# A change to a kernel

A Trainium2 kernel in raw Bass. Each change is traced through the code before it is run; then its result is given, and at the end why.

## The inputs

The reference program's inputs, by name, type and shape:

~~~text
x: float32 [4, 256, 256]
ctx_512: float32 [4, 256, 64]
L0_attn_cos: float32 [512, 16]
L0_attn_sin: float32 [512, 16]
L0_attn_Wq: float32 [256, 256]
L0_attn_Wk: float32 [256, 256]
L0_attn_Wv: float32 [256, 256]
L0_attn_Wo: float32 [256, 256]
L0_xattn_W0: float32 [8, 64, 32]
L0_xattn_a_self0: float32 [8, 32]
L0_xattn_a_neigh0: float32 [8, 32]
L0_xattn_b0: float32 [8, 32]
L0_xattn_W1: float32 [8, 256, 32]
L0_xattn_a_self1: float32 [8, 32]
L0_xattn_a_neigh1: float32 [8, 32]
L0_xattn_b1: float32 [8, 32]
L0_ffn_w1: float32 [682, 256]
L0_ffn_w3: float32 [682, 256]
L0_ffn_w2: float32 [256, 682]
L1_attn_Wq: float32 [256, 256]
L1_attn_Wk: float32 [256, 256]
L1_attn_Wv: float32 [256, 256]
L1_attn_Wo: float32 [256, 256]
L1_xattn_Wq: float32 [2048, 256]
L1_xattn_w_kc_q: float32 [16, 128, 192]
L1_xattn_w_kc_kv: float32 [16, 128, 64]
L1_xattn_W_qr: float32 [16, 192, 64]
L1_xattn_W_kr: float32 [16, 64, 64]
L1_xattn_Wo: float32 [256, 2048]
L1_ffn_gate_kernel: float32 [256, 8]
L1_ffn_wi_0: float32 [8, 256, 256]
L1_ffn_wi_1: float32 [8, 256, 256]
L1_ffn_wo: float32 [8, 256, 256]
~~~

## The kernel

This version passes the check below. Parts that the changes do not touch are left out, as marked.

~~~python
from contextlib import ExitStack
import numpy as np
import concourse.bass as bass
from concourse import mybir
F32 = mybir.dt.float32
F32R = mybir.dt.float32r
BF16 = mybir.dt.bfloat16
U32 = mybir.dt.uint32
ALU = mybir.AluOpType
ACT = mybir.ActivationFunctionType
AX = mybir.AxisListType
P = 128
B, S, D = 4, 256, 256
NPAIR = 2
TILES = B * S // P
TPP = TILES // NPAIR
PT = TPP * P
CTX = 64
GH, GO = 8, 32
HID = 682
HC = 6
HP = HC * P
AH, AD = 16, 16
MH, MK, MCQ, MR = 16, 128, 192, 64
QCH = MCQ // 2
NE = 8
# ... lines 27 to 32 stand in the diff
                  wd_qkv, wd_o, m_q, m_kcq, m_qr, m_kr, m_kckv, m_o, gate_w, moe, c_ident, c_block,
                  c_tri, c_rope, c_mrope, c_sel, c_iota, out):
    ctx = ExitStack()
    with ctx:
        def sb(name, shape, dt=F32):
            return ctx.enter_context(nc.sbuf_tensor(name, shape, dt))
        def sem(name):
            return ctx.enter_context(nc.semaphore(name))
        def over(*regions):
# ... lines 42 to 46 left out
        def carve(region, at, *dims, rows=P):
# ... lines 48 to 51 left out
            elif len(dims) == 3:
# ... lines 53 to 66 left out
        block_mask = sb("block_mask", [P, P + GH])
        rope = sb("rope", [P, 2, 2, 2, AD])
        mrope = sb("mrope", [P, 2, 2, CTX])
        sel_r = sb("sel_r", [TR, GH, P], F32R)
# ... lines 71 to 75 left out
        GF = GH * GO + GH
        GW = GF + TR
# ... lines 78 to 89 left out
        MW = sb("MW", [P, 6144])
        mq, mkcq = carve(MW, 0, 8, D), carve(MW, 2048, 2, 8, P, rows=QCH)
        mqr, mkr = carve(MW, 4096, 8, MCQ, rows=MR), carve(MW, 5632, 8, MR, rows=MR)
        raw = [carve(MW, a, b) for a, b in ((0, 2 * HP), (2 * HP, 2 * HP), (4 * HP, HC * D))]
        mkckv, mo = carve(MW, 0, MH, CTX), carve(MW, 1024, MH, D)
        WC = sb("WC", [P, 2, MH * CTX])
        WE = sb("WE", [P, MH // 2, D])
        sel = WE[0:TR, 0:4, :].rearrange("p a (b n) -> p (a b) n", b=2)
# ... lines 98 to 102 left out
        NV = P + GH
# ... lines 104 to 116 left out
        ft = [carve(A1, 1024 * i, TPP, D) for i in range(2)]
        mask = [carve(A1, 2048 + 1024 * i, TPP, D) for i in range(2)]
        sneg = [carve(A1, 4096 + 32 * i, TPP, GH) for i in range(2)]
# ... lines 120 to 123 left out
        trow = [carve(R1, 512 * i, PT, rows=TR) for i in range(2)]
# ... lines 125 to 134 left out
        nmax_d = sb("nmax_d", [P, 4, 2])
        gm, silu_m = carve(A1, 0, 4, PT), carve(A1, 2048, 2, PT)
        logits, top8, top_i = carve(A1, 3072, TILES, NE), carve(A1, 3136, TILES, 8), carve(A1, 3200, TILES, 8)
        top_f = carve(A1, 3264, TILES, 8)
        gap, w_first, w_second = carve(A1, 3328, TILES), carve(A1, 3336, TILES), carve(A1, 3344, TILES)
        pick1, pick2 = carve(A1, 3352, TILES, NE), carve(A1, 3416, TILES, NE)
        combine = carve(A1, 3480, TILES, NE)
        rec_d = sb("rec_d", [P, D])
        fold_g, fold_b = carve(A0, 0, 2, 512, rows=QCH), carve(A0, 1024, 512)
# ... lines 144 to 150 stand in the diff
        consts_ready, casts_ready = sem("consts"), sem("casts")
        pool_link, dve_link = sem("pool_link"), sem("dve_link")
        y_ready, r_done, stats_ready, rstd_ready = sem("y_ready"), sem("r_done"), sem("stats"), sem("rstd_s")
        x_ready, xt_ps, xt_ready, xl_ready = sem("x_ready"), sem("xt_ps"), sem("xt_ready"), sem("xl_ready")
        q_ps, kv_ps, f_min, f_exp, f_done, v_done = (sem("a_" + n) for n in "q_ps kv_ps min exp feat v".split())
        kva_ps, kvm_done, nd_ps, a_tok_done, at_ps, at_done = (sem("a_" + n) for n in "kva_ps kvm nd_ps tok at_ps at".split())
        wg_done, ft_ps, ft_done, tr_ps, tr_done, trow_done, tb_ps = (
            sem("b_" + n) for n in "wg ft_ps ft tr_ps tr trow tb".split())
        b_tc, b_a2, b_lr, b_e, b_exp, b_rec, b_norm = (sem("b_" + n) for n in "tc a2 lr e exp rec norm".split())
        b_pt, b_evd, b_eva, b_av, b_m, b_em, b_h = (sem("b_" + n) for n in "pt evd eva av m em h".split())
        sum_ps, sums_done, abs_done, quant = (sem("c_" + n) for n in "sum_ps sums abs quant".split())
        h1_ps, c_silu, c_g, c_hi, c_lo = (sem("c_" + n) for n in "h_ps silu g hi lo".split())
        d_zero = sem("d_zero")
        qkv_ps, d_rope, d_v, rp_ps, d_qkt = (sem("d_" + n) for n in "qkv_ps rope v rp_ps qkt".split())
        d_t1, d_s, d_max, d_exp, d_pt, d_evd, d_eva, d_av, d_fin = (
            sem("d_" + n) for n in "t1 s max exp pt evd eva av fin".split())
        fo_g, fo_gs, fo_b, fo_bs, fo_c, fo_cs, fo_e, fo_es = (
            sem("fo_" + n) for n in "g gs b bs c cs e es".split())
        kvr_done, kvt_ps, kvt_done, qc_ps, qc_done = (sem("e_" + n) for n in "kvr kvt_ps kvt qc_ps qc".split())
        e_s, e_max, e_exp, e_norm, e_pt, e_evd, e_eva, e_av, e_ctx = (
            sem("e_" + n) for n in "s max exp norm pt evd eva av ctx".split())
        lg_ps, gap_done, gap_ready, gap_exp = (sem("f_" + n) for n in "lg_ps lg gap gap_exp".split())
        m_h, m_silu, m_g, m_y, m_acc = (sem("m_" + n) for n in "h silu g y acc".split())
# ... lines 174 to 179 left out
        def _(sp):
            def load(dst, src, what):
                sp.dma_start(dst, src).then_inc(ld[what], 16)
            load(XT[:, :, 0:PT], x_t[:, :, 0:PT], "xt0")
            load(WA[:, 0:2048], wa, "wa")
            load(XT[:, :, PT:2 * PT], x_t[:, :, PT:2 * PT], "xt1")
            load(block_mask[:], c_block, "block")
            load(ident[:], c_ident, "ident")
            load(X[:], x, "x")
            for src, dst, what in zip((ffn1, ffn3, ffn2), raw, ("ffn1", "ffn3", "ffn2")):
                load(dst, src, what)
            load(wg0[:, 0:GH * GO], gat_w0, "wg0")
            load(CT[:], ctx_t, "ctxt")
            load(a_bc, gat_a.partition_broadcast(P), "ga")
            load(wg1[:, :, 0:GH * GO], gat_w1, "wg1")
            load(sel[:], c_sel, "sel")
            load(gbias[:], gat_b, "gb")
            load(tri[:], c_tri, "tri")
            load(rope[:], c_rope, "rope")
            load(mrope[:], c_mrope, "mrope")
            load(KVR[:, :, 0, :], ctx_rows, "ctxr")
# ... lines 201 to 218 stand in the diff
            sp.wait_ge(fo_e, 4)
            for e in range(NE):
                if e >= 4:
                    sp.wait_ge(m_y, 2 * 2 * (e - 3))
                sp.dma_start(MW[:, (e % 4) * 1536:(e % 4 + 1) * 1536], moe[:, e, :]).then_inc(slot_ld[e % 4], 16)
            for p in range(NPAIR):
                sp.wait_ge(x_ready, 5 * TILES + TPP * (p + 1))
                sp.dma_start(out[:, TPP * p:TPP * (p + 1), :], X[:, TPP * p:TPP * (p + 1), :]).then_inc(stored, 16)
            sp.wait_ge(stored, 16 * NPAIR)
        @block.tensor
        def _(pe):
            freed = [()] * 8
            def claim(b, *freed_by):
                for s_, v_ in freed[b]:
                    pe.wait_ge(s_, v_)
                freed[b] = freed_by
                return bank[b]
            def transpose(dst, src):
                return pe.transpose(dst, src, ident[:])
            def norm_transposes(L, p):
                pe.wait_ge(x_ready, L * TILES + TPP * (p + 1))
                for c in range(2):
                    n = (2 * (L - 1) + p) * 2 + c
                    ps = claim(6 + c, (xl_ready, n + 1) if L == 1 else (xt_ready, n + 1))
# ... lines 243 to 245 left out
            def project_out(L, p, banks, lhs, rhs, chunks):
                for tt in range(TPP):
                    n = L * TILES + TPP * p + tt
                    if tt % 2 == 0:
                        ps = claim(banks[tt // 2], (r_done, n + 2))
# ... lines 251 to 254 left out
            def project_in(p):
                pe.wait_ge(ld[f"xt{p}"], 16)
                if p == 0:
                    pe.wait_ge(ld["wa"], 16)
                for oc in range(2):
                    ps = claim(oc, (f_done, 6 * p + oc + 1))
# ... lines 261 to 264 left out
                for tt in range(TPP):
                    ps = claim(2 + tt, (f_done, 6 * p + tt + 3), (v_done, TPP * p + tt + 1))
# ... lines 267 to 270 left out
            def linear_attention(p):
                for j in range(2):
                    ps = claim(6 + j, (kvm_done, 2 * p + j + 1))
# ... lines 274 to 281 left out
                for tt in range(TPP):
                    ps = claim(tt, (a_tok_done, TPP * p + tt + 1))
# ... lines 284 to 286 left out
                        last = pe.matmul(ps[:, c * NV:(c + 1) * NV], qf[p][:, c, tt * P:(tt + 1) * P],
                                         kvm[:, tt // 2, c, :], start=True, stop=True)
                    last.then_inc(nd_ps, 1)
            def linear_out(p):
                ps = [claim(4 + c, (at_done, 2 * p + c + 1)) for c in range(2)]
                for tt in range(TPP):
                    pe.wait_ge(a_tok_done, TPP * p + tt + 1)
                    for c in range(2):
                        last = transpose(ps[c][:, tt * P:(tt + 1) * P], a_tok[:, tt % 2, c * P:(c + 1) * P])
# ... lines 296 to 304 stand in the diff
                    pe.wait_ge(b_h, 4 * p + 4)
                    pe.wait_ge(wg_done, 2)
                nch = 1 if l == 0 else 2
                def weights(c, a, b):
# ... lines 309 to 321 stand in the diff
                last.then_inc(tr_ps, 1)
            def neighbour_rows(hh):
                lp, h = hh // GH, hh % GH
                if h == 0:
                    pe.wait_ge(trow_done, lp + 1)
                ps = claim(h % 2, (b_tc, hh + 1))
                pe.matmul(ps[:], sel_r[:, h, :], trow[lp % 2], start=True, stop=True).then_inc(tb_ps, 1)
            def gat_turn(n):
                pe.wait_ge(b_norm, n + 1)
                ps = claim(2 + n % 2, moved(b_evd, b_eva, n))
# ... lines 332 to 336 left out
            def gat_mix(n):
                lp, i = n // 16, n % 16
                h, j = i // 2, i % 2
                b_ = 4 + 2 * (h // 4) + j
                if h % 4 == 0:
                    claim(b_, (b_m, 4 * lp + 2 * (h // 4) + j + 1))
                wait_moved(pe, b_evd, b_eva, n)
                q = 32 * (h % 4)
                for mt in range(2):
                    last = pe.matmul(bank[b_][q:q + GO, 0:S], ft[lp % 2][:, 2 * j + mt, h * GO:(h + 1) * GO],
                                     ptb[:, n % 2, mt * S:(mt + 1) * S], start=(mt == 0), stop=(mt == 1))
                last.then_inc(b_av, 1)
            def gat_out(p):
                pe.wait_ge(b_h, 8 + 4 * p + 4)
                for tt in range(TPP):
                    n = TILES + TPP * p + tt
                    if tt % 2 == 0:
                        ps = claim(6 + tt // 2, (r_done, n + 2))
                    for c in range(2):
                        last = transpose(ps[:, (tt % 2) * D + c * P:(tt % 2) * D + (c + 1) * P],
# ... lines 357 to 363 stand in the diff
                for k in range(GN + 6):
                    if k % 2 == 0 and 2 <= k // 2 + 1 < GN // 2:
                        neighbour_rows(k // 2 + 1)
                    if 3 <= k < GN + 3:
# ... lines 368 to 377 stand in the diff
            def weight_sums():
                pe.wait_ge(abs_done, 3)
                ps = claim(5, (sums_done, 1))
                pe.matmul(ps[:, 0:3], ones[:], abs_sum[:], start=True, stop=True).then_inc(sum_ps, 1)
            def stage_c(p):
                pe.wait_ge(quant, 3)
                pe.wait_ge(xl_ready, 2 * (p + 1))
                for k in range(HC):
                    n = HC * p + k
                    for part, w in enumerate((w1t, w3t)):
                        ps = claim(2 * part + n % 2, (c_g, n + 1))
# ... lines 389 to 392 left out
                    norm_transposes(1, 1)
                    turn_context()
                for tt in range(TPP):
                    n = 2 * TILES + TPP * p + tt
                    if tt % 2 == 0:
                        ps = claim(4 + tt // 2, (r_done, n + 2))
                    for i, (k, g_) in enumerate((k, g_) for k in range(HC) for g_ in (hg_lo, hg_hi)):
                        if tt == 0:
                            pe.wait_ge(c_lo, HC * p + k + 1)
# ... lines 402 to 435 stand in the diff
                    ps = claim(q, (fo_es, q + 1))
                    for h in range(4 * q, 4 * q + 4):
                        last = pe.matmul(ps[64 * (h % 2):64 * (h % 2) + 64, (h // 2 % 2) * D:(h // 2 % 2 + 1) * D],
                                         mkckv[:, h, :], mo[:, h, :], start=True, stop=True)
                    last.then_inc(fo_e, 1)
            def stage_d(p):
                pe.wait_ge(ld["wd"], 32)
                pe.wait_ge(casts_ready, 1)
                pe.wait_ge(xt_ready, 4 + 2 * (p + 1))
                for tt in range(TPP):
                    n = TPP * p + tt
                    t = (TPP * p + tt) * P
                    ps, ps2 = claim(n % 2, (d_t1, n + 1)), claim(2 + n % 2, (d_v, n + 1))
# ... lines 449 to 459 left out
                def scores(i):
                    n, j, h = 32 * p + i, i // AH, i % AH
                    ps = claim(i % 3, (d_exp, n + 1))
# ... lines 463 to 470 left out
                def turn(i):
                    n = 32 * p + i
                    pe.wait_ge(d_exp, n + 1)
                    ps = claim(3 + i % 2, moved(d_evd, d_eva, n))
# ... lines 475 to 477 left out
                def mix(i):
                    n, j, h = 32 * p + i, i // AH, i % AH
                    g = 8 * p + 4 * j + h // 4
                    b_ = 5 + g % 2
                    if h % 4 == 0:
                        claim(b_, (d_fin, g + 1))
                    wait_moved(pe, d_evd, d_eva, n)
                    q = 32 * (h % 4)
                    for part in range(2):
                        for kt in range(2):
                            w = vp[:, 2 * j + kt, h * 32:(h + 1) * 32] if part == 0 else ones[:, 0:32]
                            last = pe.matmul(bank[b_][q:q + 32, part * S + kt * P:(part + 1) * S], w,
# ... lines 490 to 501 left out
            def turn_heads(p, tt):
                n = TPP * p + tt
                pe.wait_ge(d_rope, n + 1)
                for half in range(2):
                    ps = claim(4 + half, (d_qkt, 2 * n + half + 1))
# ... lines 507 to 509 left out
            def turn_context():
                pe.wait_ge(kvr_done, 1)
                for p in range(NPAIR):
                    ps = claim(6 + p, (kvt_done, p + 1))
# ... lines 514 to 517 left out
            def stage_e(p):
                pe.wait_ge(xt_ready, 8 + 2 * (p + 1))
                pe.wait_ge(fo_cs, 4)
                for m in range(8):
                    ps = claim(m % 4, (qc_done, 8 * p + m + 1))
                    for c in range(2):
                        last = pe.matmul(ps[:], WC[:, c, m * P:(m + 1) * P], XT[:, c, p * PT:(p + 1) * PT],
# ... lines 525 to 528 left out
                def scores(i):
                    n, j, h = 32 * p + i, i // MH, i % MH
                    ps = claim(i % 3, (e_exp, n + 1))
# ... lines 532 to 536 left out
                def turn(i):
                    n = 32 * p + i
                    pe.wait_ge(e_norm, n + 1)
                    ps = claim(3 + i % 2, moved(e_evd, e_eva, n))
# ... lines 541 to 545 left out
                def mix(i):
                    n, j, h = 32 * p + i, i // MH, i % MH
                    g = 8 * p + 4 * j + h // 4
                    b_ = 5 + g % 2
                    if h % 4 == 0:
                        claim(b_, (e_ctx, g + 1))
                    wait_moved(pe, e_evd, e_eva, n)
                    q = 64 * (h % 2)
                    for lt in range(2):
                        last = pe.matmul(bank[b_][q:q + 64, (h // 2 % 2) * S:(h // 2 % 2 + 1) * S],
# ... lines 556 to 568 left out
            def gate(p):
                pe.wait_ge(xt_ready, 12 + 2 * (p + 1))
                pe.wait_ge(ld["gate"], 16)
                ps = claim(4, (gap_done, p + 1))
# ... lines 573 to 578 left out
            def expert_in(e, p):
                pe.wait_ge(slot_ld[e % 4], 16 * (e // 4 + 1))
                slot = (e % 4) * 1536
                for mc in range(2):
                    n = (2 * e + p) * 2 + mc
                    for part in range(2):
                        w = carve(MW, slot + 512 * part, 2, D)
                        ps = claim(2 * part + n % 2, (m_g, n + 1))
# ... lines 587 to 590 left out
            def expert_out(e, p):
                g = 2 * e + p
                pe.wait_ge(m_g, 2 * g + 2)
                w = carve(MW, (e % 4) * 1536 + 1024, 2, D)
                for tp in range(2):
                    ps = claim(4 + 2 * (g % 2) + tp, (m_acc, TPP * g + 2 * tp + 2))
# ... lines 597 to 606 left out
            pe.wait_ge(ld["ident"], 16)
# ... lines 608 to 625 left out
            gate(0)
            expert_in(0, 0)
            norm_transposes(4, 1)
            gate(1)
# ... lines 630 to 635 left out
        def _(act):
            def copy(dst, src, scale=1.0):
                return act.activation(dst, src, ACT.Copy, scale=scale)
            def norm_moves(L, p):
                for c in range(2):
                    n = (2 * (L - 1) + p) * 2 + c
                    act.wait_ge(xt_ps, n + 1)
                    if L == 1:
                        copy(xh[p][:, c, :], bank[6 + c][:]).then_inc(xt_ready, 1)
                        continue
                    copy(XT[:, c, p * PT:(p + 1) * PT], bank[6 + c][:]).then_inc(xt_ready, 1)
            def stage_a(p):
                for i in range(6):
                    n = 6 * p + i
                    if i < TPP:
                        act.wait_ge(kv_ps, TPP * p + i + 1)
                        copy(vo[p][:, i, :, 0:P], bank[2 + i][:, D:2 * D].rearrange("p (c n) -> p c n", c=2))\
                            .then_inc(v_done, 1)
                    act.wait_ge(f_min, n + 1)
                    w = 512 if i < 2 else D
                    act.activation(fmin[:, n % 3, 0:w], fmin[:, n % 3, 0:w], ACT.Exp).then_inc(f_exp, 1)
            def linear_out(p):
# ... lines 658 to 674 stand in the diff
                    act.wait_ge(b_a2, 2 * hh - 2)
# ... lines 676 to 682 stand in the diff
                        neighbour_rows(k // 2 + 1)
                    if 1 <= k <= GN:
                        n = k - 1
                        act.wait_ge(b_e, n + 1)
                        if n >= 3:
                            act.wait_ge(b_pt, n - 2)
                        if n >= 4:
                            act.wait_ge(b_norm, n - 3)
                        for s in range(2):
                            last = act.activation(pb[:, n % 3, s * S:(s + 1) * S], eb[:, n % 2, s * S:(s + 1) * S],
                                                  ACT.Exp, bias=nmax_b[:, n % 4, s:s + 1], scale=-1.0,
                                                  accum_out=sum_b[:, n % 4, s:s + 1])
                        last.then_inc(b_exp, 1)
                    n = k - 4
                    if 0 <= n < GN and n % 2:
                        act.wait_ge(b_pt, n + 1)
# ... lines 699 to 724 stand in the diff
                    copy(WE[:, 2 * q:2 * q + 2, :], bank[q][:].rearrange("p (a n) -> p a n", a=2)).then_inc(fo_es, 1)
            def stage_c(p):
                if p:
                    act.wait_ge(y_ready, 2 * TILES + TPP)
                for k in range(HC + 1):
                    n = HC * p + k
                    if k < HC:
                        act.wait_ge(h1_ps, n + 1)
                        if n >= 2:
# ... lines 734 to 736 left out
                    if k:
                        act.wait_ge(c_g, n)
                        copy(hg_hi[:, k - 1, :], hg[:, (n - 1) % 2, :]).then_inc(c_hi, 1)
            def turn_context():
                for p in range(NPAIR):
                    act.wait_ge(kvt_ps, p + 1)
                    copy(KVT[:, p * PT:(p + 1) * PT], bank[6 + p][:]).then_inc(kvt_done, 1)
            def stage_d(p):
                if p == 0:
                    act.wait_ge(d_zero, 1)
                def move_heads(tt):
                    for half in range(2):
                        n = 2 * (TPP * p + tt) + half
                        act.wait_ge(rp_ps, n + 1)
                        copy(qkt[:, 4 * half:4 * half + 4, tt * P:(tt + 1) * P],
                             bank[4 + half][:].rearrange("p (c n) -> p c n", c=4)).then_inc(d_qkt, 1)
                for tt in range(TPP):
                    n = TPP * p + tt
                    act.wait_ge(qkv_ps, n + 1)
                    copy(vp[:, tt, :].rearrange("p (h i) -> p h i", h=AH)[:, :, 0:AD],
# ... lines 757 to 760 left out
                for k in range(34):
# ... lines 762 to 772 left out
                    if i >= 0 and i % 2:
# ... lines 774 to 777 left out
                        copy(ptd[:, i % 2, :], bank[3 + i % 2][:, 0:384]).then_inc(d_eva, 1)
            def stage_e(p):
                for m in range(8):
                    act.wait_ge(qc_ps, 8 * p + m + 1)
                    copy(qc[:, m, :], bank[m % 4][:]).then_inc(qc_done, 1)
                for k in range(37):
# ... lines 784 to 794 left out
                    if 0 <= i < 32 and i % 2:
# ... lines 796 to 799 left out
                        copy(pte[:, i % 2, :], bank[3 + i % 2][:]).then_inc(e_eva, 1)
                    i = k - 5
                    if i >= 0 and i % 4 == 3:
                        n, q = 32 * p + i, i // 4
                        act.wait_ge(e_av, n + 1)
                        copy(ctx_lat_t[:, 2 * (q % 4):2 * (q % 4) + 2, (q // 4) * S:(q // 4 + 1) * S],
                             bank[5 + q % 2][:].rearrange("p (a n) -> p a n", a=2)).then_inc(e_ctx, 1)
            def gate(p):
# ... lines 808 to 837 left out
            gate(0)
            expert_in(0, 0)
            norm_moves(4, 1)
            gate(1)
# ... lines 842 to 844 left out
        def _(dve):
# ... lines 846 to 850 left out
            def gat_weights():
                dve.wait_ge(ld["ga"], 16)
                dve.wait_ge(ld["wg0"], 16)
                dve.wait_ge(ld["wg1"], 16)
                for step, (w, rows, first) in enumerate(((wg0[:, :], CTX, 0), (wg1[:, 0, :], P, 2), (wg1[:, 1, :], P, 2))):
                    for k in range(2):
                        t = prod_tmp[0:rows, :]
                        link(dve.tensor_tensor(t, w[:, 0:GH * GO], a_bc[0:rows, first + k, :], ALU.mult))
                        for o in (GH * GO,) if k == 0 else (GF, GF + 32):
                            last = dve.tensor_reduce(w[:, o:o + GH], t.rearrange("p (h o) -> p h o", h=GH), AX.X, ALU.add)
                        link(last)
                    if rows == CTX or step == 2:
                        dve.sem_inc(wg_done, 1)
            def norm_stats(L, p):
                if L:
                    dve.wait_ge(x_ready, (L - 1) * TILES + TPP * (p + 1))
                for tt in range(TPP):
                    T = TPP * p + tt
                    n = L * TILES + T
                    if L < 5:
                        dve.wait_ge(y_ready, n - tt % 2 + 2)
                        b_ = {0: (6, 7), 1: (6, 7), 2: (4, 5), 3: (3, 4), 4: (3, 4)}[L][tt // 2]
                        y = bank[b_][:, (tt % 2) * D:(tt % 2 + 1) * D]
                        if L == 2:
                            dve.scalar_tensor_tensor(R[:, T, :], y, out_scale[:], X[:, T, :], ALU.mult, ALU.add)\
# ... lines 876 to 886 left out
            def norm_scale(L, p):
                dve.wait_ge(rstd_ready, 2 * L + p + 1)
                dve.wait_ge(stats_ready, 2 * L + p + 1)
                for tt in range(TPP):
                    T = TPP * p + tt
                    dve.tensor_scalar(X[:, T, :], R[:, T, :], mean_var[:, T, 0:1], rstd[:, T:T + 1],
                                      ALU.subtract, ALU.mult).then_inc(x_ready, 1)
# ... lines 894 to 917 left out
            def linear_attention(p):
                if p == 0:
                    dve.wait_ge(ld["block"], 16)
                else:
                    dve.wait_ge(nd_ps, TPP)
                for j in range(2):
                    dve.wait_ge(kva_ps, 2 * p + j + 1)
                    for c in range(2):
                        last = dve.tensor_tensor(kvm[:, j, c, :], bank[6 + j][:, c * NV:(c + 1) * NV],
                                                 block_mask[:], ALU.mult)
# ... lines 928 to 930 left out
                for tt in range(TPP):
# ... lines 932 to 939 left out
                    for c in range(2):
                        last = dve.tensor_tensor(a_tok[:, n % 2, c * P:(c + 1) * P].rearrange("p (h i) -> p h i", i=AD),
                                                 num_den[:, c, 0:P].rearrange("p (h i) -> p h i", i=AD),
                                                 d[:, c, :].unsqueeze(2).broadcast_to([P, 8, AD]), ALU.mult)
                    last.then_inc(a_tok_done, 1)
            def gat_mask(lp):
                p = lp % 2
                dve.wait_ge(x_ready, TPP * (p + 1))
                if lp >= 2:
                    dve.wait_ge(b_e, 16 * (lp - 1))
                link(dve.tensor_scalar(mask[lp % 2][:, :, :], X[:, TPP * p:TPP * (p + 1), :], 1.0, -1e10,
                                       ALU.subtract, ALU.mult))
# ... lines 952 to 963 stand in the diff
                        dve.wait_ge(b_exp, n + 1)
                        dve.reciprocal(sum_b[:, n % 4, :], sum_b[:, n % 4, :]).then_inc(b_rec, 1)
                    if k < GN and k % 16 == 0:
                        gat_mask(k // 16)
                    if k < GN:
                        n, lp, h, j = k, k // 16, k // 2, k % 2
                        if k == 0:
                            dve.wait_ge(ft_done, TPP)
                        dve.wait_ge(b_tc, h + 1)
# ... lines 973 to 975 left out
                        for s in range(2):
                            last = dve.scalar_tensor_tensor(
                                nl[:, n % 2, s * S:(s + 1) * S], tneg[:, h % 2, j * S:(j + 1) * S],
                                sneg[lp % 2][:, 2 * j + s, h % GH:h % GH + 1], a2[:, n % 2, s * S:(s + 1) * S],
# ... lines 980 to 984 left out
                        for s in range(2):
                            last = dve.tensor_tensor_reduce(eb[:, n % 2, s * S:(s + 1) * S], nl[:, n % 2, s * S:(s + 1) * S],
                                                            mask[lp % 2][:, 2 * j + s, :], 1.0, BIG, ALU.add, ALU.min,
# ... lines 988 to 995 left out
                    n = k - 6
                    if 0 <= n < GN and n // 2 % 4 == 3:
                        lp, g, j = n // 16, n // 8 % 2, n % 2
                        f = 4 * lp + 2 * g + j
                        dve.wait_ge(b_av, n + 1)
                        if f >= 2:
                            dve.wait_ge(b_h, f - 1)
                        ps = bank[4 + 2 * g + j][:, 0:S]
# ... lines 1004 to 1010 stand in the diff
                        dve.wait_ge(b_em, f + 1)
                        dve.wait_ge(b_m, f + 1)
                        dve.scalar_tensor_tensor(ht[lp % 2][:, g, j * S:(j + 1) * S], g_m[:, j, :], -1.0, g_v[:, j, :],
                                                 ALU.add, ALU.add).then_inc(b_h, 1)
                    if k == 20:
                        context_rope()
                    if k == 48 + 9:
                        norm_stats(1, 0)
                    if k == 48 + 12:
                        norm_scale(1, 0)
            def weight_abs():
                for i, (w, what) in enumerate(zip(raw, ("ffn1", "ffn3", "ffn2"))):
                    dve.wait_ge(ld[what], 16)
                    dve.tensor_reduce(abs_sum[:, i:i + 1], w, AX.X, ALU.add,
                                      apply_absolute_value=True).then_inc(abs_done, 1)
            def weight_scales():
                dve.wait_ge(sum_ps, 1)
                for dst, f in ((half_scale, 0.5), (neg_half, -0.5), (full_scale, 1.0)):
                    last = dve.tensor_scalar(dst[:], bank[5][:, 0:3], f / (HID * D), None, ALU.mult)
                last.then_inc(sums_done, 1)
            def ternary_weights():
                dve.wait_ge(sums_done, 1)
                dve.tensor_tensor(out_scale[:], full_scale[:, 1:2], full_scale[:, 2:3], ALU.mult)
                for i, w in enumerate(raw):
# ... lines 1035 to 1038 left out
                    dve.scalar_tensor_tensor(carve(ternary, 2 * HP * i, n), w, half_scale[:, i:i + 1],
                                             below[:, 0:n], ALU.is_gt, ALU.subtract).then_inc(quant, 1)
                dve.wait_ge(quant, 3)
            def context_rope():
                dve.wait_ge(ld["ctxr"], 16)
                dve.wait_ge(ld["mrope"], 16)
                kv, hf = KVR[:, :, 0, :], CTX // 2
                dve.wait_ge(y_ready, TILES)
                for s in range(2):
                    dve.tensor_tensor(kv_cos[:, s::2, :], kv[:, s::2, :],
                                      mrope[:, 0, s, :].unsqueeze(1).broadcast_to([P, B, CTX]), ALU.mult)
                    for a in range(2):
                        last = dve.tensor_tensor(kv_sin[:, s::2, a * hf:(a + 1) * hf], kv[:, s::2, (1 - a) * hf:(2 - a) * hf],
                                                 mrope[:, 1, s, a * hf:(a + 1) * hf].unsqueeze(1).broadcast_to([P, B, hf]),
                                                 ALU.mult)
# ... lines 1054 to 1057 left out
            def x_rest(p):
                for c in range(2):
                    dve.wait_ge(xt_ready, 2 * p + c + 1)
                    dve.tensor_tensor(xl[p][:, c, :], bank[6 + c][:], xh[p][:, c, :].bitcast(F32), ALU.subtract)\
                       .then_inc(xl_ready, 1)
            def stage_c(p):
# ... lines 1064 to 1067 left out
                for k in range(HC + 1):
                    n = HC * p + k
                    if k < HC:
# ... lines 1071 to 1073 left out
                        dve.tensor_tensor(hg[:, n % 2, :], silu_c[:, n % 2, :], bank[2 + n % 2][:], ALU.mult)\
                           .then_inc(c_g, 1)
                    if k:
                        dve.wait_ge(c_hi, n)
                        dve.wait_ge(c_g, n)
                        dve.tensor_tensor(hg_lo[:, k - 1, :], hg[:, (n - 1) % 2, :], hg_hi[:, k - 1, :].bitcast(F32),
                                          ALU.subtract).then_inc(c_lo, 1)
            def stage_d(p):
                if p == 0:
                    dve.wait_ge(d_zero, 1)
                    dve.wait_ge(ld["rope"], 16)
                for tt in range(TPP):
# ... lines 1086 to 1094 left out
                    dve.tensor_tensor(heads(t1), qk, table(0, 0, AD), ALU.mult)
                    for a in range(2):
                        last = dve.tensor_tensor(heads(t2)[:, :, :, a * hf:(a + 1) * hf],
                                                 qk[:, :, :, (1 - a) * hf:(2 - a) * hf],
                                                 table(1, a * hf, (a + 1) * hf), ALU.mult)
# ... lines 1100 to 1106 left out
                for k in range(36):
# ... lines 1108 to 1125 left out
                    if i >= 0 and i % 4 == 3:
# ... lines 1127 to 1132 left out
                        dve.tensor_tensor(atd[:, q % 4, (q // 4) * S:(q // 4 + 1) * S], ps[:, 0:S], rec_d[:], ALU.mult)\
                           .then_inc(d_fin, 1)
            def stage_e(p):
                for k in range(36):
# ... lines 1137 to 1144 left out
                    if 0 <= i < 32:
# ... lines 1146 to 1150 left out
                        for s in range(2):
                            w = pe_[:, i % 3, s * S:(s + 1) * S]
                            last = dve.tensor_scalar(w, w, rec_e[:, n % 4, s:s + 1], None, ALU.mult)
# ... lines 1154 to 1161 left out
            def gate(p):
# ... lines 1163 to 1170 left out
                dve.tensor_tensor(gap[:, a:b], top8[:, a:b, 1], top8[:, a:b, 0], ALU.subtract).then_inc(gap_ready, 1)
# ... lines 1172 to 1178 left out
                link(dve.tensor_tensor(w_second[:, a:b], w_first[:, a:b], gap[:, a:b], ALU.mult))
                if p == 0:
                    dve.wait_ge(ld["iota"], 16)
                for T in range(a, b):
                    dve.tensor_scalar(pick1[:, T, :], iota8[:], top_f[:, T, 0:1], w_first[:, T:T + 1], ALU.is_equal, ALU.mult)
                    last = dve.tensor_scalar(pick2[:, T, :], iota8[:], top_f[:, T, 1:2], w_second[:, T:T + 1],
                                             ALU.is_equal, ALU.mult)
                link(last)
                link(dve.tensor_tensor(combine[:, a:b, :], pick1[:, a:b, :], pick2[:, a:b, :], ALU.add))
            def expert_gates(e, p):
                g = 2 * e + p
                for mc in range(2):
# ... lines 1191 to 1194 left out
                    dve.tensor_tensor(gm[:, n % 4, :], silu_m[:, n % 2, :], bank[2 + n % 2][:], ALU.mult)\
                       .then_inc(m_g, 1)
            def expert_sum(e, p):
                g = 2 * e + p
                for tt in range(TPP):
# ... lines 1200 to 1205 left out
                    dve.scalar_tensor_tensor(R[:, T, :], bank[4 + 2 * (g % 2) + tt // 2][:, (tt % 2) * D:(tt % 2 + 1) * D],
                                             combine[:, T, e:e + 1], (R if e else X)[:, T, :], ALU.mult, ALU.add)\
                       .then_inc(m_acc, 1)
            dve.wait_ge(ld["ident"], 16)
            dve.wait_ge(ld["tri"], 16)
            dve.tensor_copy(ident_b[:], ident[:])
            dve.wait_ge(ld["sel"], 16)
# ... lines 1213 to 1220 left out
            dve.wait_ge(ld["x"], 16)
# ... lines 1222 to 1227 left out
            dve.wait_ge(ld["gb"], 16)
# ... lines 1229 to 1245 left out
            gate(0)
            expert_gates(0, 0)
            gate(1)
# ... lines 1249 to 1259 left out
        def _(pool):
# ... lines 1261 to 1275 left out
            pool.memset(wg0[:, GF + GH:GF + 32], 0.0)
            pool.memset(wg1[:, :, GF + GH:GF + 32], 0.0)
# ... lines 1278 to 1280 left out
            def fifth(n):
# ... lines 1282 to 1285 left out
                for s in range(2):
                    last = pool.tensor_scalar(a2[:, n % 2, s * S:(s + 1) * S], tneg[:, h % 2, j * S:(j + 1) * S],
                                              sneg[n // 16 % 2][:, 2 * j + s, h % GH:h % GH + 1], 0.2, ALU.add, ALU.mult)
                last.then_inc(b_a2, 1)
            fifth(0)
            for k in range(GN + 3):
                if k + 1 < GN:
                    fifth(k + 1)
                n = k - 2
                if 0 <= n < GN:
                    pool.wait_ge(b_rec, n + 1)
                    for s in range(2):
                        w = pb[:, n % 3, s * S:(s + 1) * S]
                        last = pool.tensor_scalar(w, w, sum_b[:, n % 4, s:s + 1], 1.0, ALU.mult, ALU.mult)
                    last.then_inc(b_norm, 1)
                if k == 48 + 9:
                    inverse_std(1, 0)
            inverse_std(1, 1)
            pool.wait_ge(y_ready, 2 * TILES)
            pool.memset(rp, 0.0)
            pool.memset(vp, 0.0).then_inc(d_zero, 1)
            for L in range(2, 6):
                for p in range(NPAIR):
                    inverse_std(L, p)
INPUTS = ("x x_t ctx_rows ctx_t wa gat_w0 gat_w1 gat_a gat_b ffn1 ffn3 ffn2 wd_qkv wd_o m_q m_kcq m_qr m_kr "
          "m_kckv m_o gate_w moe c_ident c_block c_tri c_rope c_mrope c_sel c_iota").split()
def constants():
    ident = np.eye(P, dtype=np.float32)
# ... lines 1314 to 1326 left out
    sel = np.zeros((TR, GH, P), np.float32)
    for h in range(GH):
# ... lines 1329 to 1332 left out
def lay_out(i):
# ... lines 1334 to 1343 left out
    a["gat_w0"] = i["L0_xattn_W0"].transpose(1, 0, 2).reshape(CTX, GH * GO)
    a["gat_w1"] = chunks(i["L0_xattn_W1"].transpose(1, 0, 2).reshape(D, GH * GO))
# ... lines 1346 to 1356 left out
    a["m_q"] = i["L1_xattn_Wq"].reshape(MH, MK, D).transpose(1, 0, 2).reshape(MK, MH * D)
    a["m_kcq"] = i["L1_xattn_w_kc_q"].transpose(2, 0, 1).reshape(2, QCH, MH, MK).transpose(1, 0, 2, 3)
    a["m_qr"] = i["L1_xattn_W_qr"].transpose(2, 0, 1)
    a["m_kr"] = i["L1_xattn_W_kr"].transpose(2, 0, 1)
# ... lines 1361 to 1382 left out
~~~

## The check

Each version is built for the chip and then run in the instruction-level simulator with its race detector on. The run must end, and the outputs must be finite and agree with the reference within bounds. A version can fail by a data race, a semaphore race, a deadlock, NaN or inf, wrong values, a read of memory that it has not written, or a refusal by the build. The simulator fills memory that was never written with NaN and refuses most reads of bytes that still belong to an earlier tile. The race detector takes semaphore waits and drains, with what follows from them, as order. Queue order serves between TensorE's matmuls and transposes, except in the row-tile case below; on another engine it does not order a compute instruction's write after an earlier compute instruction's read, whatever the distance. It also counts as data races, when nothing orders them, two engines on one PSUM bank and 32-partition quadrant, reads included; two matmuls from different row tiles of one tiling mode into one bank and quadrant; and two Pool instructions in which different Q7 cores both read or both write the same 16 partitions, the cores being counted from each operand's start partition. A wait on an engine's compute instruction covers its earlier compute instructions. Most reads of SBUF or PSUM bytes last written under another tensor's name are refused, padding included.

## Change 1, to the kernel above

~~~diff
--- before.py
+++ after.py
@@ -27,6 +27,10 @@
 TR = 32 + GH
 GN = 2 * NPAIR * GH * 2
 LN_EPS = 1e-5
+FOLDS = {22: (0, "g", 0, 6), 23: (0, "g", 1, 7), 30: (0, "b", 0, 4), 31: (0, "b", 1, 4), 32: (0, "b", 2, 4),
+         33: (0, "b", 3, 4), 35: (0, "c", 0, 5), 36: (0, "c", 1, 5), 38: (0, "c", 2, 6), 39: (0, "c", 3, 6),
+         46: (1, "g", 0, 4), 47: (1, "g", 1, 5), 48: (1, "b", 0, 4), 49: (1, "b", 1, 4), 50: (1, "b", 2, 4),
+         51: (1, "b", 3, 4), 54: (1, "c", 0, 7), 55: (1, "c", 1, 7), 56: (1, "c", 2, 6), 57: (1, "c", 3, 6)}
 NEG = -1e30
 BIG = 3e38
 def build_decoder(nc, x, x_t, ctx_rows, ctx_t, wa, gat_w0, gat_w1, gat_a, gat_b, ffn1, ffn3, ffn2,
@@ -144,7 +148,7 @@
         kv_cos, kv_sin = carve(A0, 2048, TILES, CTX), carve(A0, 2560, TILES, CTX)
         bank = [ctx.enter_context(nc.psum_tensor(f"bank{i}", [P, 512], F32)) for i in range(8)]
         names = ("xt0 xt1 x wa ident block wg0 wg1 ga gb ctxt ctxr sel tri rope mrope iota ffn1 ffn3 ffn2 "
-                 "wd fold0 fold1 fold2 gate").split()
+                 "wd fold_r0 fold_b0 fold_q0 fold_r1 fold_b1 fold_q1 fold2 gate").split()
         ld = {n: sem("ld_" + n) for n in names}
         slot_ld = [sem(f"ld_slot{i}") for i in range(4)]
         stored = sem("stored")
@@ -201,18 +205,20 @@
             load(iota8[:], c_iota, "iota")
             load(gate_sb[:], gate_w, "gate")
             sp.wait_ge(quant, 3)
-            load(MW[:, 0:2048], m_q[:, 0:2048], "fold0")
-            load(mkcq, m_kcq[:, :, 0:8, :], "fold0")
-            load(mqr, m_qr[:, 0:8, :], "fold0")
-            load(mkr, m_kr[:, 0:8, :], "fold0")
+            load(mqr, m_qr[:, 0:8, :], "fold_r0")
+            load(mkr, m_kr[:, 0:8, :], "fold_r0")
+            load(mkcq, m_kcq[:, :, 0:8, :], "fold_b0")
+            load(MW[:, 0:2048], m_q[:, 0:2048], "fold_q0")
             sp.wait_ge(y_ready, TILES)
             sp.dma_start(WA[:, 0:1536], wd_qkv).then_inc(ld["wd"], 16)
             sp.dma_start(WA[:, 1536:2560], wd_o).then_inc(ld["wd"], 16)
+            sp.wait_ge(fo_g, 2)
+            load(mqr, m_qr[:, 8:16, :], "fold_r1")
+            load(mkr, m_kr[:, 8:16, :], "fold_r1")
+            sp.wait_ge(fo_b, 1)
+            load(mkcq, m_kcq[:, :, 8:16, :], "fold_b1")
             sp.wait_ge(fo_c, 2)
-            load(MW[:, 0:2048], m_q[:, 2048:4096], "fold1")
-            load(mkcq, m_kcq[:, :, 8:16, :], "fold1")
-            load(mqr, m_qr[:, 8:16, :], "fold1")
-            load(mkr, m_kr[:, 8:16, :], "fold1")
+            load(MW[:, 0:2048], m_q[:, 2048:4096], "fold_q1")
             sp.wait_ge(fo_c, 4)
             load(mkckv, m_kckv, "fold2")
             load(mo, m_o, "fold2")
@@ -296,9 +302,11 @@
                     last.then_inc(at_ps, 1)
                 pe.wait_ge(at_done, 2 * p + 2)
                 project_out(0, p, (6, 7), lambda k, tt: at0[:, k, tt * P:(tt + 1) * P], lambda k: wa_o[:, k, :], 2)
-            def node_features(lp):
+            def node_features(lp, step):
                 l, p = lp // 2, lp % 2
-                if l == 0:
+                if step:
+                    pass
+                elif l == 0:
                     pe.wait_ge(ld["ctxt"], 16)
                     pe.wait_ge(wg_done, 1)
                 else:
@@ -309,13 +317,14 @@
                     return wg0[:, a:b] if l == 0 else wg1[:, c, a:b]
                 def nodes(c, a, b):
                     return CT[:, p * PT + a:p * PT + b] if l == 0 else ht[p][:, c, a:b]
-                for tt in range(TPP):
-                    ps = claim(4 + tt % 2, (ft_done, TPP * lp + tt + 1))
+                if step < TPP:
+                    ps = claim(6 + step % 2, (ft_done, TPP * lp + step + 1))
                     for c in range(nch):
-                        last = pe.matmul(ps[:, 0:GF], nodes(c, tt * P, (tt + 1) * P), weights(c, 0, GF),
+                        last = pe.matmul(ps[:, 0:GF], nodes(c, step * P, (step + 1) * P), weights(c, 0, GF),
                                          start=(c == 0), stop=(c == nch - 1))
                     last.then_inc(ft_ps, 1)
-                ps = claim(4, (trow_done, lp + 1))
+                    return
+                ps = claim(6, (trow_done, lp + 1))
                 for c in range(nch):
                     last = pe.matmul(ps[0:TR, :], weights(c, GF, GW), nodes(c, 0, PT),
                                      start=(c == 0), stop=(c == nch - 1))
@@ -357,7 +366,8 @@
                                          ht[p][:, c, tt * P:(tt + 1) * P])
                     last.then_inc(y_ready, 1)
             def stage_b():
-                node_features(0)
+                for step in range(TPP + 1):
+                    node_features(0, step)
                 pe.wait_ge(casts_ready, 1)
                 neighbour_rows(0)
                 neighbour_rows(1)
@@ -368,10 +378,10 @@
                         gat_turn(k - 3)
                     if 5 <= k < GN + 5:
                         gat_mix(k - 5)
-                    if k % 16 == 13 and k // 16 < 3:
-                        node_features(k // 16 + 1)
-                    if k >= 23 and (k - 23) // 16 < 2 and (k - 23) % 16 < 5:
-                        fold_queries((k - 23) // 16, (k - 23) % 16)
+                    if 8 <= k % 16 < 13 and k // 16 < 3:
+                        node_features(k // 16 + 1, k % 16 - 8)
+                    if k in FOLDS:
+                        fold_queries(*FOLDS[k])
                     if k == 48 + 8:
                         gat_out(0)
                 gat_out(1)
@@ -402,34 +412,41 @@
                         last = pe.matmul(ps[:, (tt % 2) * D:(tt % 2 + 1) * D], g_[:, k, tt * P:(tt + 1) * P],
                                          w2t[:, k, :], start=(i == 0), stop=(i == 2 * HC - 1))
                     last.then_inc(y_ready, 1)
-            def fold_queries(w, step):
-                if step < 2:
-                    if step == 0:
-                        pe.wait_ge(ld[f"fold{w}"], 64)
-                    ps = claim(6 + step, (fo_gs, 2 * w + step + 1))
-                    for h in range(4 * step, 4 * step + 4):
+            def fold_queries(w, product, i, b_):
+                if product == "g":
+                    if i == 0:
+                        pe.wait_ge(ld[f"fold_r{w}"], 32)
+                    ps = claim(b_, (fo_gs, 2 * w + i + 1))
+                    for h in range(4 * i, 4 * i + 4):
                         for q in range(2):
                             at = (h % 4) * P + q * MR
                             last = pe.matmul(ps[0:QCH, at:at + MR], mqr[:, h, q * QCH:(q + 1) * QCH],
                                              mkr[:, h, :], start=True, stop=True)
                     last.then_inc(fo_g, 1)
-                elif step == 2:
-                    pe.wait_ge(fo_gs, 2 * w + 2)
-                    ps = claim(6, (fo_bs, w + 1))
-                    for h in range(8):
+                elif product == "b":
+                    ps = bank[b_]
+                    if i == 0:
+                        pe.wait_ge(fo_gs, 2 * w + 2)
+                        pe.wait_ge(ld[f"fold_b{w}"], 16)
+                        claim(b_, (fo_bs, w + 1))
+                    for h in (2 * i, 2 * i + 1):
                         for q in range(2):
                             last = pe.matmul(ps[:, h * MR:(h + 1) * MR], mkcq[:, q, h, :],
                                              fold_g[:, h // 4, (h % 4) * P + q * MR:(h % 4) * P + (q + 1) * MR],
                                              start=(q == 0), stop=(q == 1))
-                    last.then_inc(fo_b, 1)
+                    if i == 3:
+                        last.then_inc(fo_b, 1)
                 else:
-                    c = step - 3
-                    pe.wait_ge(fo_bs, w + 1)
-                    ps = claim(7 - c, (fo_cs, 2 * w + c + 1))
-                    for h in range(8):
+                    c, ps = i // 2, bank[b_]
+                    if i % 2 == 0:
+                        pe.wait_ge(fo_bs, w + 1)
+                        pe.wait_ge(ld[f"fold_q{w}"], 16)
+                        claim(b_, (fo_cs, 2 * w + c + 1))
+                    for h in range(4 * (i % 2), 4 * (i % 2) + 4):
                         last = pe.matmul(ps[:, h * MR:(h + 1) * MR], mq[:, h, c * P:(c + 1) * P],
                                          fold_b[:, h * MR:(h + 1) * MR], start=True, stop=True)
-                    last.then_inc(fo_c, 1)
+                    if i % 2:
+                        last.then_inc(fo_c, 1)
             def fold_outputs():
                 pe.wait_ge(ld["fold2"], 32)
                 for q in range(4):
@@ -658,17 +675,18 @@
                 act.wait_ge(at_ps, TPP * (p + 1))
                 for c in range(2):
                     copy(at0[:, c, :], bank[4 + c][:]).then_inc(at_done, 1)
-            def node_features(lp):
+            def node_features(lp, step):
                 u = lp % 2
-                if lp >= 2:
+                if lp >= 2 and step == 0:
                     act.wait_ge(b_e, 16 * (lp - 1))
                     act.wait_ge(b_a2, 16 * (lp - 1))
-                for tt in range(TPP):
-                    act.wait_ge(ft_ps, TPP * lp + tt + 1)
-                    copy(ft[u][:, tt, :], bank[4 + tt % 2][:, 0:GH * GO])
-                    copy(sneg[u][:, tt, :], bank[4 + tt % 2][:, GH * GO:GH * GO + GH], -1.0).then_inc(ft_done, 1)
-                act.wait_ge(tr_ps, lp + 1)
-                copy(trow[u], bank[4][0:TR, :], -1.0).then_inc(tr_done, 1)
+                if step < TPP:
+                    act.wait_ge(ft_ps, TPP * lp + step + 1)
+                    copy(ft[u][:, step, :], bank[6 + step % 2][:, 0:GH * GO])
+                    copy(sneg[u][:, step, :], bank[6 + step % 2][:, GH * GO:GH * GO + GH], -1.0).then_inc(ft_done, 1)
+                else:
+                    act.wait_ge(tr_ps, lp + 1)
+                    copy(trow[u], bank[6][0:TR, :], -1.0).then_inc(tr_done, 1)
             def neighbour_rows(hh):
                 act.wait_ge(tb_ps, hh + 1)
                 if hh >= 2:
@@ -676,7 +694,8 @@
                     act.wait_ge(b_lr, 2 * hh - 2)
                 copy(tneg[:, hh % 2, :], bank[hh % 2][:]).then_inc(b_tc, 1)
             def stage_b():
-                node_features(0)
+                for step in range(TPP + 1):
+                    node_features(0, step)
                 neighbour_rows(0)
                 for k in range(GN + 8):
                     if k % 2 == 0 and k // 2 + 1 < GN // 2:
@@ -699,26 +718,26 @@
                         if n >= 2:
                             act.wait_ge(b_av, n - 1)
                         copy(ptb[:, n % 2, :], bank[2 + n % 2][:]).then_inc(b_eva, 1)
-                    n = k - 6
+                    n = k - 7
                     if 0 <= n < GN and n // 2 % 4 == 3:
                         f = n // 8 * 2 + n % 2
                         act.wait_ge(b_m, f + 1)
                         act.activation(g_m[:, f % 2, :], g_m[:, f % 2, :], ACT.Exp).then_inc(b_em, 1)
-                    if k % 16 == 13 and k // 16 < 3:
-                        node_features(k // 16 + 1)
-                    if k >= 24 and (k - 24) // 16 < 2 and (k - 24) % 16 < 5:
-                        fold_queries((k - 24) // 16, (k - 24) % 16)
-            def fold_queries(w, step):
-                if step < 2:
-                    act.wait_ge(fo_g, 2 * w + step + 1)
-                    copy(fold_g[:, step, :], bank[6 + step][0:QCH, :]).then_inc(fo_gs, 1)
-                elif step == 2:
+                    if 8 <= k % 16 < 13 and k // 16 < 3:
+                        node_features(k // 16 + 1, k % 16 - 8)
+                    if k - 1 in FOLDS:
+                        fold_queries(*FOLDS[k - 1])
+            def fold_queries(w, product, i, b_):
+                if product == "g":
+                    act.wait_ge(fo_g, 2 * w + i + 1)
+                    copy(fold_g[:, i, :], bank[b_][0:QCH, :]).then_inc(fo_gs, 1)
+                elif product == "b" and i == 3:
                     act.wait_ge(fo_b, w + 1)
-                    copy(fold_b, bank[6][:]).then_inc(fo_bs, 1)
-                else:
-                    c = step - 3
+                    copy(fold_b, bank[b_][:]).then_inc(fo_bs, 1)
+                elif product == "c" and i % 2:
+                    c = i // 2
                     act.wait_ge(fo_c, 2 * w + c + 1)
-                    copy(WC[:, c, w * 512:(w + 1) * 512], bank[7 - c][:]).then_inc(fo_cs, 1)
+                    copy(WC[:, c, w * 512:(w + 1) * 512], bank[b_][:]).then_inc(fo_cs, 1)
             def fold_outputs():
                 for q in range(4):
                     act.wait_ge(fo_e, q + 1)
@@ -952,12 +971,12 @@
             def split_rows(lp):
                 dve.wait_ge(tr_done, lp + 1)
                 rest = trow[lp % 2][32:TR, :]
-                dve.scalar_tensor_tensor(rest, bank[4][32:TR, :], -1.0, rest.bitcast(F32), ALU.mult, ALU.subtract)\
+                dve.scalar_tensor_tensor(rest, bank[6][32:TR, :], -1.0, rest.bitcast(F32), ALU.mult, ALU.subtract)\
                    .then_inc(trow_done, 1)
             def stage_b():
                 split_rows(0)
                 for k in range(GN + 9):
-                    if k % 16 == 14 and k // 16 < 3:
+                    if k % 16 == 13 and k // 16 < 3:
                         split_rows(k // 16 + 1)
                     n = k - 2
                     if 0 <= n < GN:
@@ -1004,7 +1023,7 @@
                         bias = gbias[:, 2 * (lp // 2) + g:2 * (lp // 2) + g + 1]
                         dve.tensor_scalar(g_v[:, j, :], ps, bias, 0.0, ALU.add, ALU.max)
                         dve.tensor_scalar(g_m[:, j, :], ps, bias, 0.0, ALU.add, ALU.min).then_inc(b_m, 1)
-                    n = k - 7
+                    n = k - 8
                     if 0 <= n < GN and n // 2 % 4 == 3:
                         lp, g, j = n // 16, n // 8 % 2, n % 2
                         f = 4 * lp + 2 * g + j
~~~

### Trace

1. Hunks in order.
- FOLDS maps loop index k to (w, product, i, bank).
- Semaphores fold0 and fold1 split into fold_r, fold_b and fold_q per w.
- SP loads are reordered, with new waits on fo_g and fo_b before the second-half loads.
- PE `node_features` is stepped; banks 4/5 become 6/7.
- PE `stage_b` spreads the features over k%16 = 8..12 and takes folds from FOLDS.
- PE `fold_queries` is split, with banks given per entry.
- ACT `node_features`, the g_m Exp (k-6 to k-7) and the folds (at k-1) change to match.
- DVE `split_rows` reads bank 6 at k%16==13 (was 14), and the b_h piece moves from k-7 to k-8.

2. Loads. GN = 2·2·8·2 = 64. fold_r0 gets two loads, 32; PE waits 32. fold_b0 and fold_q0 get 16 each; PE waits 16. All loads increment by 16 and only full totals are waited on, so no intermediate value matters. fold_r1, fold_b1 and fold_q1 each have their own semaphore. "fold2" is still two loads and 32.

3. Is the reuse of MW safe? mq covers 0:2048, mkcq 2048:4096 (2·8·128 = 2048), mqr 4096:5632 (8·192 = 1536), mkr 5632:6144. They are disjoint. r1 writes mqr and mkr after `sp.wait_ge(fo_g, 2)`: both w=0 g matmul groups are complete, and no other product reads those two. b1 writes mkcq after fo_b 1, which is incremented only at i==3, after all b parts (k=33). q1 writes mq after fo_c 2, incremented at i=1 and i=3 (k=36, 39). TensorE completes matmuls in program order, so the last increment covers the earlier ones. fold2 after fo_c 4 writes MW 0:1024 (mkckv, 16·64) and mo at 1024:5120 (16·256), crossing mkcq and most of mqr; fo_c 4 follows everything. raw regions were released by `sp.wait_ge(quant, 3)`, unchanged.

4. Can SP block in a cycle? SP waits y_ready TILES = 8 (linear_out, before stage_b), then fo_g 2, which needs fold_r0 only. PE at k=30 needs fold_b0, issued before. PE at k=46 needs fold_r1: after fo_g 2 (k=23). k=48 needs fold_b1, after fo_b 1 (k=33). k=54 needs fold_q1, after fo_c 2 (k=39). No forward dependence. WA's load after y_ready 8: is WA reused by earlier readers? That order is unchanged relative to the wait.

5. Claims. `freed[b]` records what frees the bank for the next claimant; a step that uses `bank[b_]` unclaimed must have no other claim between. Timetable of banks 4–7 follows. gat_mix(k-5): n=k-5, h=i//2, j; bank 4+2(h//4)+j. h in 0..3 (i=0..7): banks 4/5 at k%16 = 5..12; h 4..7: banks 6/7 at k%16 = 13..15,0..4. Claim when h%4==0: bank 4 at k%16=5, 5 at 6, 6 at 13, 7 at 14. Bank 4 ends at i=6, k%16=11; bank 5 at 12. Bank 6 ends at i=14, k%16=3; bank 7 at 4.
So 4/5 are free from k%16=12/13 to 4/5 of the next turn, and 6/7 from 4/5 to 12/13.

6. node_features at k%16 = 8..12 claims 6,7,6,7,6. The claim on bank 6 at 8 is in the 6/7 window. At 13 gat_mix claims 6, freed by trow_done. In loop order features stand after gat_mix, so k=12's claim precedes k=13's mix. Good.

Folds: k=22 (6) bank 6, k=23 (7) bank 7: window 20..28. node_features at k=24 claims bank 6, freed by fo_gs 1; fine, in order after fold 22. Within an iteration features precede folds; 22 and 23 have none. b at 30..33 bank 4: window from 28 to 36 (k%16=12→4). At k=37 mix claims 4. c0 at 35,36 bank 5: at k=38 mix claims bank 5. c1 at 38,39 bank 6: bank 6 mix ended at k=35 (i=14); k=40 features claim 6, freed by fo_cs 2. w=1: g at 46 bank 4 (bank 4 ended at 43), 47 bank 5 (ended 44). b 48..51 bank 4, claimed from fo_gs 3. Mix claims 4 at k=53, freed fo_bs 2. c0 54,55 bank 7: bank 7 mix ended at k=52. c1 56,57 bank 6: ended at 51. gat_out(0) at k=56 claims 6 and 7: `claim(6 + tt // 2, ...)` after folds in the same iteration!

7. This is the hard place. At k=56 fold c i=2 claims bank 6 with freed_by (fo_cs, 4), issues its first half; then gat_out(0) runs before k=57. Its claim(6) waits fo_cs >= 4. fo_cs 4 is incremented by ACT after `act.wait_ge(fo_c, 2*w + c + 1)` = 4. fo_c 4 is incremented by PE at k=57 (`if i % 2: last.then_inc(fo_c, 1)`), after gat_out(0) in queue order. PE would wait for itself. Does gat_out really claim 6? `ps = claim(6 + tt // 2, (r_done, n + 2))`, tt%2==0, with tt=0: claim(6). Condition: `if k == 48 + 8: gat_out(0)`, k=56, after `if k in FOLDS`. FOLDS 56: (1,"c",2,6), 57: (1,"c",3,6).

8. Is freed[6] indeed (fo_cs,4) at that point? fold_queries(1,"c",2,6): c=1, `claim(b_, (fo_cs, 2 * w + c + 1))` = (fo_cs, 4). claim sets `freed[b] = freed_by`. No claim of 6 lies between. Then gat_out calls claim(6), looping `pe.wait_ge(fo_cs, 4)`. fo_cs increments: only ACT's copy to WC, one per c product; w=0 gives 2, w=1 c=0 (k=55) gives 3, c=1 gives 4. fold_outputs increments fo_es, not fo_cs. `fo_cs` 4 is also awaited in stage_e, which agrees with a total of four. ACT's part sits at k-1=57, waiting for fo_c 4. fo_c increments: k=36, 39, 55, 57. So fo_c is 3 when PE halts.

9. Could the printed elisions rescue it? The lines after `if k == 48 + 8` are printed: `gat_out(0)`, then `gat_out(1)` after the loop. The first lines of gat_out wait b_h 8+0+4 = 12, then claim at tt=0. TILES = 8, TPP = 4; the claim is unconditional there. Does b_h 12 arrive before? f up to 11 means lp=2, g=1, n=46,47; DVE at k=n+8 = 55, mixes at PE k=52; no new dependence on later PE work beyond the turns already issued at k=56, at most n=53. DVE k=55 needs b_exp, score work, tb neighbours already issued. So PE reaches the claim and stops.

10. Remaining places. ACT at k=15 runs Exp for f only at n=k-7 and DVE finishes at n=k-8; on DVE the b_m at k-6 for f=2,3 waits b_h f-1, so g_m's two slots hold: b_m f at k=n+6, b_h f-1 at n-1+8 or earlier groups, and f alternates with gap 8 in k, so f-2 is done at n-8+8=n. Closed. ft[u] and sneg[u] for lp 2 are written at ACT k=40 after `b_e, 16`, long past; readers of ft in PE mixing for lp 0 end at k=20, covered by later events (PE's ft_ps matmul at k=40 follows them). For lp=3, `b_e, 32` at k=56: node_features for lp 3 occurs at k=40..44 since k//16+1=3 at k//16=2; `b_e, 16*(3-1)=32` is due at DVE k≈31. Closed. For lp=2 it occurs at k=24..28 with b_e 16; ft[0] is read by gat_mix n≤15 at k≤20, before ft_ps at 24.

Node features lp=2 needs b_h 4 at PE k=24: f=3 is n=15, DVE k=23, fine. lp=3 at k=40 needs b_h 8: n=31, DVE k=39; DVE k=39 needs PE turns far earlier; ACT's Exp at k=38. No cycle seen.

11. Weighing. PE's wait for fo_cs 4 precedes, in its own queue, the matmul that raises fo_c to 4, on which that copy depends. This holds on every schedule. No race or bad read earlier was found: banks, MW regions and semaphores up to k=56 close. Forecast: the run stops with PE in gat_out(0), ACT waiting on fo_c.

Verdict before the run: it deadlocks (chance of passing: 4 in 100).

### Result

The version deadlocked.

~~~text
DeadlockException: Deadlock detected!
simulate(): machine quiescent with 19 timeline(s) still parked — deadlock:
  Core 0: PE waits for ACT, ACT waits for PE.
  Core 0: PE is stuck at I-759 (Matmult, kernel.py:323): fo_cs (Sem208) is 1 and must be >= 2. ACT I-4420 (Activation, kernel.py:655) would add 1, but comes 2 instructions after I-4417, where ACT is stuck; 2 more instructions would add to it.
  Core 0: ACT is stuck at I-4417 (Activation, kernel.py:655): b_ft_ps (Sem159) is 12 and must be >= 13. PE I-760 (Matmult, kernel.py:323) would add 1, but comes 1 instruction after
~~~

## Trying a fix

PE waits for `fo_cs` 2 at `node_features(3, 0)`, k=40: the fold at k=38 left bank 6 freed by `(fo_cs, 2)`. That PE matmul is I-760's predecessor, whose group raises `b_ft_ps` from 12 to 13. ACT's k=40 calls `node_features(3, 0)`, which waits for 13, before `fold_queries(*FOLDS[39])`, whose copy raises `fo_cs` to 2. The change moved features to bank 6 and kept ACT's old order. ACT must drain the earlier fold first, so the two calls swap. The same slip stands at k=56, as step 7 found: `gat_out(0)` claims bank 6 before fold k=57. Moving w=1's c folds to 52..55 completes them first; banks 6 and 7 are free after mixes at 51 and 52.

~~~diff
--- before.py
+++ after.py
@@ -31,5 +31,5 @@
          33: (0, "b", 3, 4), 35: (0, "c", 0, 5), 36: (0, "c", 1, 5), 38: (0, "c", 2, 6), 39: (0, "c", 3, 6),
          46: (1, "g", 0, 4), 47: (1, "g", 1, 5), 48: (1, "b", 0, 4), 49: (1, "b", 1, 4), 50: (1, "b", 2, 4),
-         51: (1, "b", 3, 4), 54: (1, "c", 0, 7), 55: (1, "c", 1, 7), 56: (1, "c", 2, 6), 57: (1, "c", 3, 6)}
+         51: (1, "b", 3, 4), 52: (1, "c", 0, 6), 53: (1, "c", 1, 6), 54: (1, "c", 2, 7), 55: (1, "c", 3, 7)}
 NEG = -1e30
 BIG = 3e38
@@ -724,8 +724,8 @@
                         act.wait_ge(b_m, f + 1)
                         act.activation(g_m[:, f % 2, :], g_m[:, f % 2, :], ACT.Exp).then_inc(b_em, 1)
+                    if k - 1 in FOLDS:
+                        fold_queries(*FOLDS[k - 1])
                     if 8 <= k % 16 < 13 and k // 16 < 3:
                         node_features(k // 16 + 1, k % 16 - 8)
-                    if k - 1 in FOLDS:
-                        fold_queries(*FOLDS[k - 1])
             def fold_queries(w, product, i, b_):
                 if product == "g":
~~~

At k=40 ACT now copies the fold PE finished at k=39 before asking for new features. `gat_out(0)` waits for `fo_cs` 3 and 4, both raised from matmuls already issued. The new risk is PE's k=52, which waits for `fo_bs` 2 from ACT's k=52 and `b_m` 11 from DVE's k=52; both appear to need only earlier PE work, though some of their lines are left out. A pass is likely. Chance of passing: 86 in 100.

The patched version passed the check.

The run confirms the two hunks together; it was not run on a chip, and neither hunk was run alone, so the k=56 stop and its cure rest on the code. The patch cures the fault. Swapping the calls is one way to make ACT drain the fold first; by the printed code, moving w=0's second c product to k=37 and 38 would also do, but that was not run. "The same slip" is wrong: at k=56 PE waits for its own later matmul. Given up are two trips between `fold_b`'s last product and w=1's first c fold.

## Why change 1 failed

The deciding rule, that each engine's queue blocks in order, comes from the code and message; the Trainium skill on TensorE has ScalarE as strict FIFO and MATMULs in program order. In the passing kernel features used banks 4/5 and folds 6/7, so neither waited on the other, and w=1's folds ended at k=43, well before `gat_out(0)`. A chip would hang too.

The trace in hindsight. The outcome was reached by a wrong cause: steps 7 and 8 found the k=56 self-wait, by the code a real second fault that the failing run never reached; the patched version does not have it. Step 6 wrote "k=40 features claim 6, freed by fo_cs 2" and did not look where ACT raises it.

False:
- Step 8, "So fo_c is 3 when PE halts": PE halts at k=40, after the increments of k=36 and 39 only, so it is 2.
- Step 9, "So PE reaches the claim and stops": PE stops at k=40.
- Step 10, "ACT at k=15 runs Exp": n=8 fails the test; the first are at k=13 and 14.
- Step 10, "for lp 2 are written at ACT k=40": lp 2 is written at k=24..28, as the step says later; k=40..44 is lp 3.
- Step 10, "For lp=3, `b_e, 32` at k=56": ACT waits for it at k=40, where `node_features(3, 0)` stands, as the same sentence goes on to say.
- Step 10, "No cycle seen": the cycle is at k=40.
- Step 11, "semaphores up to k=56 close" and "the run stops with PE in gat_out(0), ACT waiting on fo_c": PE stops in `node_features(3, 0)` and ACT waits for `b_ft_ps` 13.

The runs leave open the k=56 stop by itself.

To carry over. When two pipelined activities are moved onto one PSUM bank, check for each claim that the release needs no matmul which the claimant issues after that claim, either directly or through a wait that stands earlier in the freeing engine's queue. The order inside one loop trip counts.
